# A change to a kernel

A Trainium2 kernel in raw Bass. Each change is traced through the code before it is run; then its result is given, and at the end why.

## The inputs

From the reference program:

~~~python
kernel_name = 'mk_gnn_ffn_d2_gnn_r32_0a91ad'
~~~

The reference program's inputs, by name, type and shape:

~~~text
x: float32 [3125, 256]
src: int32 [50000]
dst: int32 [50000]
edge_type_16: int32 [50000]
L0_gnn_W_self: float32 [3, 256, 256]
L0_gnn_W_neigh: float32 [3, 256, 256]
L0_gnn_bias: float32 [3, 256]
L0_ffn_gamma: float32 [256]
L0_ffn_beta: float32 [256]
L0_ffn_Wr: float32 [256, 8]
L0_ffn_br: float32 [8]
L0_ffn_W1: float32 [8, 256, 512]
L0_ffn_b1: float32 [8, 512]
L0_ffn_W2: float32 [8, 512, 256]
L0_ffn_b2: float32 [8, 256]
L1_gnn_relvectors: float32 [16, 256]
L1_gnn_w_ih: float32 [768, 256]
L1_gnn_w_hh: float32 [768, 256]
L1_gnn_b_ih: float32 [768]
L1_gnn_b_hh: float32 [768]
L1_ffn_gate_w: float32 [256, 16]
L1_ffn_gate_b: float32 [16]
L1_ffn_w1: float32 [16, 256, 512]
L1_ffn_b1: float32 [16, 512]
L1_ffn_w2: float32 [16, 512, 256]
L1_ffn_b2: float32 [16, 256]
L1_ffn_gamma: float32 [256]
L1_ffn_beta: float32 [256]
~~~

## The kernel

This version passes the check below. Parts that the changes do not touch are left out, as marked.

~~~python
from contextlib import ExitStack
import numpy as np
import concourse.bass as bass
from concourse import mybir
F32 = mybir.dt.float32
F16 = mybir.dt.float16
I32 = mybir.dt.int32
ALU = mybir.AluOpType
ACT = mybir.ActivationFunctionType
AX = mybir.AxisListType
P = 128
N_NODES = 3125
D = 256
# ... lines 14 to 16 left out
NT = -(-N_NODES // P)
NP = NT * P
LAST = N_NODES - (NT - 1) * P
REL_ROW = -(-LAST // 32) * 32
EROWS = 80
ECOLS = N_EDGES // EROWS
BLOCK = 125
KB = ECOLS // BLOCK
# ... lines 25 to 43 left out
BANK = 512
# ... lines 45 to 52 left out
def max_tiles(experts):
    return 2 * NP // P + experts
# ... lines 55 to 62 left out
        def sem(name):
            self.held.append(self.nc.alloc_semaphore(tag + name))
            return self.held[-1]
# ... lines 66 to 68 left out
def tile_loop(engine, step, n=2, ahead=0, behind=0):
    first = max(1, -(-behind // n))
    whole = (NT - ahead) // n
    for t in range(first * n):
        step(t // n, t % n)
    with engine.Fori(first, whole) as k:
        for b in range(n):
            step(k, b)
    for t in range(whole * n, NT):
        step(t // n, t % n)
def past(t):
    return isinstance(t, int) and t >= NT
def early(t):
    return isinstance(t, int) and t < 0
def rows(t):
    return bass.ds(t * P, P)
def used_rows(t, whole=False):
    return slice(0, REL_ROW) if isinstance(t, int) and t == NT - 1 and not whole else slice(0, P)
def tile_of(a, t):
    return a[:, bass.ds(t, 1), :].rearrange("p a d -> p (a d)")
# ... lines 89 to 94 left out
def build_counts(nc, ins, cst, dr):
    with ExitStack() as ctx:
        sb = lambda n, s, d=F32: ctx.enter_context(nc.sbuf_tensor(n, s, d))
        sem = cst.semaphores.stage("graph_")
        pb = lambda n: ctx.enter_context(nc.psum_tensor(n, [P, BANK], F32))
# ... lines 100 to 115 left out
        first = sb("first", [EROWS, KB])
        block_no, block_i = sb("block_no", [P, WG]), sb("block_i", [P, WG], I32)
        inside, begin, begin_i = sb("inside", [P, WG]), sb("begin", [P, WG]), sb("begin_i", [P, WG], I32)
        key_row, key_place, key_rel, key_node = (sb(f"key_{n}", [P, NWIN], F16) for n in ("row", "place", "rel", "node"))
# ... lines 120 to 125 left out
        zeros = sb("zeros", [P, D])
# ... lines 127 to 137 left out
        consts, slow_consts, zeroed, filled = sem("consts"), sem("slow_consts"), sem("zeroed"), sem("filled")
# ... lines 139 to 162 left out
        with nc.Block() as block:
            @block.sync
            def _(sp):
# ... lines 166 to 171 left out
                sp.wait_ge(zeroed, 1)
                load_layer(sp, ins, cst, 0)
                for g in range(WG):
# ... lines 175 to 183 stand in the diff
                    out, pattern, base=base, channel_multiplier=step, allow_small_or_imprecise_dtypes=True)
                nc.gpsimd.memset(tail[:], TAG + (NOWHERE << 16)).then_inc(padded, 1)
                iota(base[:], [[WIN, NWIN]])
                iota(limit[:], [[WIN * P, WG]], step=WIN)
# ... lines 188 to 192 left out
                iota(row_no[:], [[1, P], [0, SUB]])
                iota(place_no[:], [[1, PLACES], [0, SUB]]).then_inc(consts, 1)
# ... lines 195 to 197 left out
                for g in range(WG):
                    pool.indirect_dma_start(rows_at[:, g, :], None, blocks, bass.IndirectOffsetOnAxis(
                        ap=block_i[:, g:g + 1], axis=0)).then_inc(rows_loaded[g], 16)
                for g in range(WG):
                    if g < 2:
                        pool.wait_ge(begin_ready, g + 1)
                    pool.indirect_dma_start(edges[:, g, :], None, dr.packed, bass.IndirectOffsetOnAxis(
                        ap=begin_i[:, g:g + 1], axis=0)).then_inc(edges_loaded[g], 16)
# ... lines 206 to 220 left out
                iota(cell_no[:], [[1, SLOW_S * SLOW_N]]).then_inc(slow_consts, 1)
                pool.wait_ge(bank_done, ALL_MOVED)
                nc.gpsimd.memset(cst.counts[:, :, STEPS * WSTEP * WIN:NP], 0.0).then_inc(padded, 1)
            @block.vector
            def _(dve):
                shr, shl, both, either = (ALU.logical_shift_right, ALU.logical_shift_left, ALU.bitwise_and, ALU.bitwise_or)
                nc.vector.memset(zeros[:], 0.0).then_inc(zeroed, 1)
# ... lines 228 to 327 left out
                edge, node, tile_no, rel, row, u, low_u, key, node_key, tile_off = (x.bitcast(F32) for x in words_of[0:10])
# ... lines 329 to 334 left out
                def slow_step(block, t, c, k):
# ... lines 336 to 381 left out
                    nc.vector.tensor_scalar(is_cell_rel[:, 0:N_REL], cell_no[here, 0:N_REL], rel, None, ALU.is_equal).then_inc(slow_hot, 1)
# ... lines 383 to 390 left out
                dve.sem_inc(slow_finished, 1)
# ... lines 392 to 400 left out
            def _(pe):
# ... lines 402 to 446 left out
                nc.tensor.matmul(ps_small[:, MISSED_COL:MISSED_COL + 1], cst.ones[:], missed[:, 0:1], start=True, stop=True,
                                 skip_group_check=True).then_inc(summed, 1)
# ... lines 449 to 457 left out
                def slow_step(block, t, c, k):
                    pe.wait_ge(slow_hot, k + 1)
                    nc.tensor.matmul(ps[0][:, 0:SLOW_S * SLOW_N], is_cell_row, is_cell, start=True, stop=True, skip_group_check=True)
                    nc.tensor.matmul(ps[1][REST_ROWS, 0:SLOW_N], is_cell_rel, is_cell_node, start=True, stop=True,
                                     skip_group_check=True).then_inc(slow_done, 1)
# ... lines 463 to 502 left out
def project(nc, ins, cst, dr, layer, source, parts):
    norm = layer == 0
    with ExitStack() as ctx:
        tag = f"proj{layer}_"
        sb = lambda n, s, d=F32: ctx.enter_context(nc.sbuf_tensor(tag + n, s, d))
        sem = cst.semaphores.stage(tag)
        weights, bias, w_loaded = cst.layer_weights, cst.layer_bias, cst.layer_loaded
        w_count = 16 * LAYER_LOADS * (layer + 1)
        B = 4
        h = [sb(f"h{b}", [P, D]) for b in range(B)]
        hn = [sb(f"hn{b}", [P, D]) for b in range(2)] if norm else h
        hT = [sb(f"hT{b}", [P, KD, P]) for b in range(2)]
        rest = [sb(f"rest{b}", [P, D]) for b in range(2)]
# ... lines 516 to 525 left out
        loop = lambda engine, step, ahead=3: tile_loop(engine, step, n=B, ahead=ahead, behind=2)
        with nc.Block() as block:
            @block.sync
            def _(sp):
                def load(t, b):
                    sp.dma_start(h[b][:], source[rows(t), :]).then_inc(h_loaded[b], 16)
# ... lines 532 to 634 left out
def aggregate(nc, ins, cst, dr, tag, parts, target, relu=False, residual=None, relations=False, mixture=None,
              next_layer=None):
    with ExitStack() as ctx:
        sb = lambda n, s, d=F32: ctx.enter_context(nc.sbuf_tensor(tag + n, s, d))
        pair = lambda n, s, d=F32: [sb(f"{n}{b}", s, d) for b in range(2)]
        bank = lambda n, s: [ctx.enter_context(nc.psum_tensor(tag + f"{n}{b}", s, F32)) for b in range(2)]
        sem = cst.semaphores.stage(tag)
        own, total, out = pair("own", [P, D]), pair("total", [P, D]), pair("out", [P, D])
        ps = bank("ps", [P, 2 * D])
        loaded = [sem(f"loaded{b}") for b in range(2)]
        stored = [sem(f"stored{b}") for b in range(2)]
        summed, taken, ready = sem("summed"), sem("taken"), sem("ready")
        if mixture is not None:
            E, router, router_bias, gamma, beta, logit = mixture
# ... lines 649 to 656 left out
            normed, turned, xT_ready, scored, logit_ready = (sem("normed"), sem("turned"), sem("xT_ready"),
                                                             sem("scored"), sem("logit_ready"))
        per_tile = 1 + (residual is not None)
        loop = lambda engine, step: tile_loop(engine, step, ahead=2, behind=3 if mixture is not None else 0)
        with nc.Block() as block:
            @block.sync
            def _(sp):
                def load(t, b):
                    sp.dma_start(own[b][:], dr.own[rows(t), :]).then_inc(loaded[b], 16)
                    if residual is not None:
                        sp.dma_start(before[b][:], residual[rows(t), :]).then_inc(loaded[b], 16)
# ... lines 668 to 695 left out
            def _(pe):
# ... lines 697 to 701 left out
                def score(u, b):
                    pe.wait_ge(w_loaded, 64)
                    pe.wait_ge(xT_ready, u + 1)
# ... lines 705 to 709 left out
                def step(k, b):
                    t = k * 2 + b
                    if not at_start(k):
                        pe.wait_ge(taken, t - 1)
# ... lines 714 to 729 left out
            def _(act):
                def copy_turned(u, b):
                    act.wait_ge(turned, u + 1)
                    nc.scalar.copy(xT[b][:], ps_t[b][:]).then_inc(xT_ready, 1)
# ... lines 734 to 746 left out
            def _(dve):
                def token(u, b, stores):
# ... lines 749 to 758 left out
                def keep_logit(u, b):
                    dve.wait_ge(scored, u + 1)
                    nc.vector.tensor_tensor(tile_of(logit, u), ps_l[b][:, 0:E], bias[:], ALU.add).then_inc(logit_ready, 1)
                def step(k, b):
# ... lines 763 to 768 left out
                    if relations:
                        nc.vector.scalar_tensor_tensor(out[b][:], ps[b][:, D:2 * D], 1.0 / LO_SCALE, total[b][:],
                                                       ALU.mult, ALU.add).then_inc(taken, 1)
                        return
                    nc.vector.scalar_tensor_tensor(total[b][:], ps[b][:, D:2 * D], 1.0 / LO_SCALE, total[b][:],
                                                   ALU.mult, ALU.add).then_inc(taken, 1)
                    dve.drain()
                    dve.wait_ge(loaded[b], (k + 1) * (16 * per_tile))
# ... lines 777 to 784 left out
                    last.then_inc(ready, 1)
# ... lines 786 to 797 left out
                if mixture is not None:
                    dve.sem_inc(logit_ready, 2)
# ... lines 800 to 804 left out
def score_rows(nc, cst, dr, tag, x, stats, E, router, router_bias, tokens, logit, beta):
    with ExitStack() as ctx:
        sb = lambda n, s, d=F32: ctx.enter_context(nc.sbuf_tensor(tag + n, s, d))
        bank = lambda n, s: [ctx.enter_context(nc.psum_tensor(tag + f"{n}{b}", s, F32)) for b in range(2)]
        sem = cst.semaphores.stage(tag)
        weights, bias = sb("router", [P, KD, E]), sb("bias", [P, E])
        dev, inv = sb("dev", [P, NT]), sb("inv", [P, NT])
        B = 4
# ... lines 813 to 818 left out
        turned, xT_ready, scored, logit_ready = sem("turned"), sem("xT_ready"), sem("scored"), sem("logit_ready")
        loop = lambda engine, step: tile_loop(engine, step, n=B, behind=B)
        with nc.Block() as block:
            @block.sync
            def _(sp):
# ... lines 824 to 826 left out
                def step(k, b):
                    t = k * B + b
                    sp.wait_ge(kept, t + 1)
                    sp.dma_start(dr.tokens[rows(t), :], tile_of(tokens, t)).then_inc(stored, 16)
# ... lines 831 to 833 left out
            def _(pe):
                pe.wait_ge(w_loaded, 32)
                def score(u, b):
                    pe.wait_ge(xT_ready, u + 1)
# ... lines 838 to 853 left out
            def _(act):
                nc.scalar.preload_act_table(ACT.Sqrt)
                nc.scalar.activation(dev[:], stats[:, :, 1], ACT.Sqrt, bias=cst.eps[:]).then_inc(std_ready, 1)
                def step(k, b):
                    t = k * B + b
                    act.wait_ge(turned, t + 1)
                    nc.scalar.copy(xT[b % 2][:], ps_t[b % 2][:]).then_inc(xT_ready, 1)
                    nc.scalar.copy(tile_of(tokens, t), xn[b][:]).then_inc(kept, 1)
                loop(act, step)
            @block.vector
            def _(dve):
                dve.sem_inc(logit_ready, 2)
# ... lines 866 to 869 left out
                def keep_logit(u, b):
                    dve.wait_ge(scored, u + 1)
                    nc.vector.tensor_tensor(tile_of(logit, u), ps_l[b][:, 0:E], bias[:], ALU.add).then_inc(logit_ready, 1)
                def step(k, b):
# ... lines 874 to 877 left out
                    nc.vector.tensor_scalar(xn[b][:], tile_of(x, t), stats[:, bass.ds(t, 1), 0], inv[:, bass.ds(t, 1)],
                                            ALU.subtract, ALU.mult).then_inc(normed, 1)
# ... lines 880 to 892 left out
def route(nc, cst, dr, tag, E, logit, plan, expert_weights):
    with ExitStack() as ctx:
        sb = lambda n, s, d=F32: ctx.enter_context(nc.sbuf_tensor(tag + n, s, d))
        sem = cst.semaphores.stage(tag)
        pb = lambda n, s: ctx.enter_context(nc.psum_tensor(tag + n, s, F32))
        MT = plan.token.shape[1]
        BITS = P.bit_length() - 1
        HALF = NP // 2
# ... lines 901 to 905 left out
        chosen = [sb(f"chosen{c}", [P, NT, E]) for c in range(2)]
        either = sb("either", [P, NT, E])
        ratio = sb("ratio", [P, NT])
        sums = sb("sums", [P, E, NT])
        upto = sb("upto", [P, E, NT])
        tiles = sb("tiles", [P, E])
        tiles_i = sb("tiles_i", [P, E], I32)
        ends = sb("ends", [P, E])
        ones = sb("ones_e", [P, E])
        base = sb("base", [P, E])
        slot = either
        slot_f = [sb(f"slot_f{c}", [P, NT]) for c in range(2)]
        slot_part = [[sb(f"slot_part{c}_{i}", [P, NT], I32) for i in range(2)] for c in range(2)]
        slot_at = [[sb(f"slot_at{c}_{i}", [P, NT], F16) for i in range(2)] for c in range(2)]
# ... lines 920 to 927 stand in the diff
        token_ready = sem("token_ready")
        with nc.Block() as block:
            @block.sync
# ... lines 931 to 941 left out
            def _(pe):
                pe.wait_ge(picked, 1)
                flat = either[:].rearrange("p t e -> p (t e)")
                nc.tensor.matmul(ps_rank[:, 0:NT * E], cst.before[:], flat, start=True, stop=True)
                nc.tensor.matmul(ps_sum[:, 0:NT * E], cst.ones[:], flat, start=True, stop=True).then_inc(ranked, 1)
# ... lines 947 to 954 stand in the diff
                dve.wait_ge(consts, 1)
                wide = lambda a: a.unsqueeze(2).to_broadcast([P, NT, E])
                for c in range(2):
                    nc.vector.tensor_reduce(top[c][:], logit[:], AX.X, ALU.max)
                    dve.drain()
                    nc.vector.tensor_tensor(key[:], logit[:], wide(top[c][:]), ALU.is_equal)
                    dve.drain()
                    nc.vector.scalar_tensor_tensor(key[:], key[:], -100.0, expert_no[:], ALU.mult, ALU.add)
# ... lines 963 to 965 left out
                    nc.vector.tensor_tensor(chosen[c][:], key[:], wide(least[:]), ALU.is_equal)
# ... lines 967 to 970 left out
                nc.vector.tensor_tensor(either[:], chosen[0][:], chosen[1][:], ALU.add).then_inc(picked, 1)
# ... lines 972 to 999 left out
                to_all = lambda a, n: a.unsqueeze(1).to_broadcast([P, n, NT])
                dve.wait_ge(numbered, 1)
                for c in range(2):
                    nc.vector.tensor_tensor(key[:], slot[:], chosen[c][:], ALU.mult)
# ... lines 1004 to 1006 left out
                    nc.vector.tensor_copy(plan.slot[c][:], slot_f[c][:])
                    dve.drain()
                    nc.vector.tensor_scalar(slot_part[c][0][:], plan.slot[c][:], P - 1, None, ALU.bitwise_and)
                    nc.vector.tensor_scalar(slot_part[c][1][:], plan.slot[c][:], BITS, None, ALU.logical_shift_right)
                    dve.drain()
                    for i in range(2):
                        nc.vector.tensor_copy(slot_at[c][i][:], slot_part[c][i][:])
# ... lines 1014 to 1023 stand in the diff
                nc.vector.tensor_scalar(least[:], ratio[:], 1.0, None, ALU.add)
                dve.drain()
                nc.vector.reciprocal(plan.weight[0][:], least[:])
# ... lines 1027 to 1033 stand in the diff
                                                                         allow_small_or_imprecise_dtypes=True)
                iota(expert_no[:], [[0, NT], [1, E]], 0)
                nc.gpsimd.memset(ones[:], 1.0)
                nc.gpsimd.memset(first_of[:], 1.0)
# ... lines 1038 to 1043 stand in the diff
                    pool.indirect_dma_start(expert_weights.fetched[b][:], None, dr.tokens, bass.IndirectOffsetOnAxis(
                        ap=plan.token[:, b:b + 1], axis=0)).then_inc(expert_weights.fetch_done[b], 16)
def open_experts(ctx, nc, cst, tag, experts, w1, w2, b1, buffers):
    weights = Weights()
    sb = lambda n, s: ctx.enter_context(nc.sbuf_tensor(tag + n, s, F32))
    sem = cst.semaphores.stage(tag)
    weights.up = [sb(f"up{b}", [P, KD, HID]) for b in range(buffers)]
    weights.down = [sb(f"down{b}", [P, KH, D]) for b in range(buffers)]
    weights.b1, weights.b1_rows, weights.b1_loaded = b1, sb("b1_rows", [experts * KH, P]), sem("b1_loaded")
    weights.fetched, weights.fetch_done = [sb(f"fetched{b}", [P, D]) for b in range(2)], [sem(f"fetch_done{b}") for b in range(2)]
    weights.loaded = [sem(f"w_loaded{b}") for b in range(buffers)]
    weights.w1, weights.w2, weights.buffers, weights.experts = w1, w2, buffers, experts
    return weights
def load_expert(sp, weights, e, b):
    sp.dma_start(weights.up[b][:], weights.w1[bass.ds(e, 1)].rearrange("a (k p) h -> p (a k) h", p=P)).then_inc(
        weights.loaded[b], 16)
    sp.dma_start(weights.down[b][:], weights.w2[bass.ds(e, 1)].rearrange("a (k p) d -> p (a k) d", p=P)).then_inc(
        weights.loaded[b], 16)
def run_experts(nc, cst, dr, tag, weights, b2, function, plan):
    with ExitStack() as ctx:
        sb = lambda n, s, d=F32: ctx.enter_context(nc.sbuf_tensor(tag + n, s, d))
        sem = cst.semaphores.stage(tag)
        pb = lambda n, s: ctx.enter_context(nc.psum_tensor(tag + n, s, F32))
        E, B = weights.experts, weights.buffers
        up, down, w_loaded = weights.up, weights.down, weights.loaded
        b1_rows, b1_loaded = weights.b1_rows, weights.b1_loaded
        b1_col = sb("b1_col", [P, E * KH])
        b2_all = sb("b2_all", [P, E, D])
# ... lines 1072 to 1087 stand in the diff
                plan.bounds[0:1, bass.ds(e, 1), :].rearrange("p e c -> p (e c)"), engines=[engine.engine],
                min_val=0, max_val=most)
            return start, nc.s_assert_within(end, 1, most, skip_runtime_bounds_check_because="an expert has a tile")
        def expert_loop(engine, step):
            with engine.Fori(0, E // B) as k:
                for b in range(B):
                    step(k * B + b, k, b, *bounds(engine, k * B + b))
# ... lines 1095 to 1132 stand in the diff
                nc.tensor.transpose(ps_b[:, 0:E * KH], b1_rows[:], cst.ident[0:E * KH, 0:E * KH]).then_inc(b1_turned, 1)
                def turn(q):
                    pe.wait_ge(x_ready, q + 1)
                    for c in range(KD):
                        last = nc.tensor.transpose(ps_x[:, c, :], x[:, c * P:(c + 1) * P], cst.ident[:])
                    last.then_inc(x_turned, 1)
                turn(0)
                def step(e, k, b, start, end):
                    with pe.Fori(start, end) as q:
                        pe.wait_ge(w_loaded[b], k * 32 + 32)
                        pe.wait_ge(xT_ready, q + 1)
# ... lines 1144 to 1149 left out
                        pe.wait_ge(y_ready, q + 1)
                        for c in range(KH):
                            if c % 2 == 0:
                                pe.wait_ge(hT_ready, q * KH + (c + 2))
                            last = nc.tensor.matmul(ps_y[:, 0:D], hT[:, c, :], down[b][:, c, :],
# ... lines 1155 to 1160 stand in the diff
                act.wait_ge(b1_turned, 1)
                nc.scalar.copy(b1_col[:], ps_b[:, 0:E * KH])
                act.drain()
                def step(e, k, b, start, end):
                    with act.Fori(start, end) as q:
                        for c in range(KH):
                            act.wait_ge(h_ready, q * KH + (c + 1))
                            nc.scalar.activation(hT[:, c, :], ps_h[c][:, 0:P], function,
                                                 bias=b1_col[:, bass.ds(e * KH + c, 1)]).then_inc(hT_ready, 1)
                expert_loop(act, step)
            @block.vector
            def _(dve):
                dve.sem_inc(y_ready, 1)
                dve.wait_ge(x_turned, 2)
                nc.vector.tensor_copy(xT[:], ps_x[:]).then_inc(xT_ready, 1)
                dve.wait_ge(b2_loaded, 16)
                def step(e, k, b, start, end):
                    with dve.Fori(start, end) as q:
                        dve.wait_ge(x_turned, q + 3)
# ... lines 1180 to 1188 stand in the diff
    with ExitStack() as ctx:
        sb = lambda n, s, d=F32: ctx.enter_context(nc.sbuf_tensor(tag + n, s, d))
        pair = lambda n, s, d=F32: [sb(f"{n}{b}", s, d) for b in range(2)]
        sem = cst.semaphores.stage(tag)
        B = 4
        y = [[sb(f"y{b}_{c}", [P, D]) for c in range(2)] for b in range(B)]
        mixed, out, small = pair("mixed", [P, D]), pair("out", [P, D]), pair("small", [P, 10])
        got = [sem(f"got{b}") for b in range(B)]
        stored = [sem(f"stored{b}") for b in range(2)]
        var_ready, std_ready, taken = sem("var_ready"), sem("std_ready"), sem("taken")
        begun, inverted = sem("begun"), sem("inverted")
        if final:
# ... lines 1201 to 1208 stand in the diff
            vectors = sb("vectors", [P, D])
            v_loaded, cleared = sem("v_loaded"), sem("cleared")
            v_hi_ready, v_rest_ready = sem("v_hi_ready"), sem("v_rest_ready")
        loop = lambda engine, step: tile_loop(engine, step, n=B, ahead=2, behind=2)
        buffer = lambda k, b: (k * 2 + b // 2, b % 2)
        with nc.Block() as block:
            @block.sync
            def _(sp):
# ... lines 1217 to 1244 stand in the diff
                    sp.wait_ge(stored[b], 16 * uses(b))
                    if not final:
                        sp.wait_ge(hn_stored[b], 16 * uses(b))
            @block.gpsimd
# ... lines 1249 to 1265 stand in the diff
                def split(u, b):
                    act.wait_ge(normed, u + 1)
                    live = used_rows(u)
                    nc.scalar.copy(tile_of(parts, u)[live, 0:D], hn[b % 2][live, :]).then_inc(hi_ready, 1)
                def low(u, b):
                    act.wait_ge(rest_ready, u + 1)
                    live = used_rows(u)
                    nc.scalar.activation(tile_of(parts, u)[live, D:2 * D], rest[b % 2][live, :], ACT.Copy,
# ... lines 1274 to 1295 left out
            def _(dve):
                if final:
                    dve.wait_ge(w_loaded, 16)
                def norm_of(u, use, b):
                    mean, inv = small[b][:, 6:7], small[b][:, 9:10]
                    if final:
                        nc.vector.scalar_tensor_tensor(normal[b][:], mixed[b][:], mean, scale[:], ALU.subtract,
                                                       ALU.mult).then_inc(centred, 1)
                    else:
                        if not early(u - 2):
                            dve.wait_ge(hn_stored[b], use * 16)
                        nc.vector.tensor_scalar(hn[b][:], out[b][:], mean, inv, ALU.subtract, ALU.mult).then_inc(normed, 1)
# ... lines 1308 to 1310 left out
                def last_of(u, use, b):
                    if not early(u - 2):
                        dve.wait_ge(stored[b], use * 16)
                    nc.vector.scalar_tensor_tensor(out[b][:], normal[b][:], small[b][:, 9:10], tile_of(base, u), ALU.mult,
                                                   ALU.add).then_inc(ready, 1)
                def remain(u, b):
# ... lines 1317 to 1319 left out
                    nc.vector.tensor_tensor(rest[b][:], hn[b][:], tile_of(parts, u)[:, 0:D], ALU.subtract).then_inc(rest_ready, 1)
                def step(k, b):
                    t = k * B + b
# ... lines 1323 to 1334 stand in the diff
                        inverse_of(t - 1, before_d)
                        if final:
                            norm_of(t - 1, before_use, before_d)
                    whole = mixed if final else out
                    if not final and not early(t - 2):
                        dve.wait_ge(stored[d], use * 16)
                    dve.wait_ge(begun, t + 1)
                    nc.vector.scalar_tensor_tensor(whole[d][:], y[b][1][:], plan.weight[1][:, bass.ds(t, 1)], mixed[d][:],
                                                   ALU.mult, ALU.add).then_inc(taken, 1)
                    if behind:
# ... lines 1345 to 1350 left out
                    dve.wait_ge(taken, t + 1)
# ... lines 1352 to 1357 left out
                u, use, d = NT - 1, (NT - 1) // 2, (NT - 1) % 2
# ... lines 1359 to 1373 left out
def gru(nc, ins, cst, dr, sums, states, source, result, stats):
    G = 3 * D
    GC = G // P
    with ExitStack() as ctx:
        sb = lambda n, s, d=F32: ctx.enter_context(nc.sbuf_tensor("gru_" + n, s, d))
        sem = cst.semaphores.stage("gru_")
        pb = lambda n, s: ctx.enter_context(nc.psum_tensor("gru_" + n, s, F32))
        B = 4
# ... lines 1382 to 1386 left out
        before = [sb(f"before{b}", [P, D]) for b in range(B)]
# ... lines 1388 to 1394 left out
        taken = [sb(f"taken{b}", [P, D]) for b in range(2)]
# ... lines 1396 to 1406 left out
        loaded = [sem(f"loaded{b}") for b in range(B)]
        turned, xT_ready, product = sem("turned"), sem("xT_ready"), sem("product")
        pre_ready, gate_ready, cand_ready, new_ready, used = (sem("pre_ready"), sem("gate_ready"), sem("cand_ready"),
                                                             sem("new_ready"), sem("used"))
        loop = lambda engine, step: tile_loop(engine, step, n=B, ahead=1)
        with nc.Block() as block:
            @block.sync
            def _(sp):
# ... lines 1415 to 1418 left out
                def step(k, b):
# ... lines 1420 to 1422 left out
                    sp.dma_start(x[b][0][:], sums[rows(t), :]).then_inc(loaded[b], 16)
                    sp.dma_start(x[b][1][:], states[rows(t), :]).then_inc(loaded[b], 16)
                    sp.dma_start(before[b][:], source[rows(t), :]).then_inc(loaded[b], 16)
                loop(sp, step)
            @block.tensor
            def _(pe):
# ... lines 1429 to 1439 left out
                def turn(b, loads):
                    pe.wait_ge(loaded[b], loads * 48)
# ... lines 1442 to 1445 left out
                def step(k, b):
# ... lines 1447 to 1449 left out
                    pe.wait_ge(xT_ready, t + 1)
# ... lines 1451 to 1464 left out
            def _(act):
# ... lines 1466 to 1469 left out
                def copy_turned(t, d):
                    act.wait_ge(turned, t + 1)
                    nc.scalar.copy(xT[d][:], ps_t[d][:]).then_inc(xT_ready, 1)
# ... lines 1473 to 1485 left out
            def _(dve):
# ... lines 1487 to 1504 left out
                def step(k, b):
# ... lines 1506 to 1511 left out
                    dve.sem_inc(pre_ready, 1)
# ... lines 1513 to 1516 left out
                    dve.wait_ge(loaded[b], (k + 1) * 48)
# ... lines 1518 to 1520 left out
                    nc.vector.tensor_scalar(taken[d][:], gate[d][:, D:2 * D], -1.0, 1.0, ALU.mult, ALU.add)
                    nc.vector.tensor_tensor(kept[d][:], kept[d][:], before[b][:], ALU.add).then_inc(used, 1)
                loop(dve, step)
                dve.drain()
                finish(NT - 1, (NT - 1) % 2)
def four_blocks(nc, ins, out):
    scratch = lambda n, r, c=D: nc.dram_tensor(n, [r, c], F32, kind="Internal").ap()
    dr = Scratch()
    dr.x0, dr.x1, dr.x2 = (scratch(f"x{i}", NP) for i in range(3))
# ... lines 1530 to 1536 stand in the diff
        cst.semaphores = Semaphores(nc)
        cst.ident, cst.ones, cst.before = sb("ident", [P, P]), sb("ones", [P, P]), sb("before", [P, P])
        cst.lo_scale, cst.eps = sb("lo_scale", [P, D]), sb("eps", [P, 1])
        with ExitStack() as graph:
            gb = lambda n, s, d=F32: graph.enter_context(nc.sbuf_tensor(n, s, d))
            cst.counts = gb("counts", [P, NT, NP], F16)
            cst.inv_deg = gb("inv_deg", [P, NT])
            E0 = ins["L0_ffn_Wr"].shape[1]
            logit0 = gb("logit0", [P, NT, E0])
            with ExitStack() as gnn:
                layers = lambda n, s: gnn.enter_context(nc.sbuf_tensor(n, s, F32))
                cst.layer_weights, cst.layer_bias = layers("layer_weights", [P, KD, 2 * D]), layers("layer_bias", [P, D])
                cst.layer_loaded = cst.semaphores.stage("layer_")("loaded")
                build_counts(nc, ins, cst, dr)
                with nc.sbuf_tensor("parts", [P, NT, 2 * D], F16) as parts:
# ... lines 1552 to 1558 left out
                                           logit0) if last else None)
            def plan_for(stack, tag, experts):
                pb = lambda n, s, d=F32: stack.enter_context(nc.sbuf_tensor(tag + n, s, d))
                plan = Plan()
# ... lines 1563 to 1569 stand in the diff
                cst.semaphores.clear()
                with ExitStack() as matrices:
                    weights = open_experts(matrices, nc, cst, "experts0_", E0, ins["L0_ffn_W1"], ins["L0_ffn_W2"],
                                           ins["L0_ffn_b1"], 2)
                    route(nc, cst, dr, "route0_", E0, logit0, plan, weights)
                    run_experts(nc, cst, dr, "experts0_", weights, ins["L0_ffn_b2"], ACT.Gelu, plan)
                with nc.sbuf_tensor("parts_rel", [P, NT, 2 * D], F16) as parts:
                    combine(nc, cst, dr, "combine0_", plan, source=dr.x1, target=dr.x2, parts=parts, normed_out=dr.hn,
                            relvectors=ins["L1_gnn_relvectors"])
                    aggregate(nc, ins, cst, dr, "agg_rel_", parts, dr.red, relations=True)
        E1 = ins["L1_ffn_gate_w"].shape[1]
        x3, stats3 = sb("x3", [P, NT, D]), sb("x3_stats", [P, NT, 2])
        gru(nc, ins, cst, dr, dr.red, dr.hn, dr.x2, x3, stats3)
        with ExitStack() as mix:
            plan = plan_for(mix, "mix1_", E1)
            tokens = mix.enter_context(nc.sbuf_tensor("tokens1", [P, NT, D], F32))
# ... lines 1586 to 1608 left out
~~~

## The check

Each version is built for the chip and then run in the instruction-level simulator with its race detector on. The run must end, and the outputs must be finite and agree with the reference within bounds. A version can fail by a data race, a semaphore race, a deadlock, NaN or inf, wrong values, a read of memory that it has not written, or a refusal by the build. The simulator fills memory that was never written with NaN and refuses most reads of bytes that still belong to an earlier tile.

## Change 1, to the kernel above

~~~diff
--- before.py
+++ after.py
@@ -175,9 +175,7 @@
                     sp.wait_ge(edges_loaded[g], 16)
                 sp.dma_start(dr.x0[0:N_NODES, :], ins["x"]).then_inc(filled, 16)
                 sp.dma_start(dr.x0[N_NODES:NP, :], zeros[0:NP - N_NODES, :]).then_inc(filled, 16)
-                with sp.Fori(0, dr.slots.shape[0] // P) as q:
-                    sp.dma_start(dr.slots[rows(q), :], zeros[:]).then_inc(filled, 16)
-                sp.wait_ge(filled, 16 * (2 + dr.slots.shape[0] // P))
+                sp.wait_ge(filled, 16 * 2)
             @block.gpsimd
             def _(pool):
                 iota = lambda out, pattern, base=0, step=0: nc.gpsimd.iota(
@@ -920,8 +918,10 @@
         number = sb("number", [P, P, NT], F16)
         token_no = sb("token_no", [P, NT], F16)
         at_place = sb("at_place", [P, P, NT], F16)
-        token_at = sb("token_at", [P, MT, NT], F16)
-        ps_rank, ps_sum, ps_token = pb("ps_rank", [P, BANK]), pb("ps_sum", [P, BANK]), pb("ps_token", [P, BANK])
+        token_at = sb("token_at", [P, 2, MT, NT], F16)
+        taken, kind, spare_row = sb("taken", [P, MT]), sb("kind", [P, MT]), sb("spare_row", [P, 1])
+        ps_rank, ps_sum = pb("ps_rank", [P, BANK]), pb("ps_sum", [P, BANK])
+        ps_token = [pb(f"ps_token{c}", [P, BANK]) for c in range(2)]
         consts, numbered = sem("consts"), sem("numbered")
         gap_ready, exp_ready, picked, ranked, placed, tokens_known = (
             sem("gap_ready"), sem("exp_ready"), sem("picked"), sem("ranked"), sem("placed"), sem("tokens_known"))
@@ -947,8 +947,9 @@
                 for c in range(2):
                     pe.wait_ge(placed, c + 1)
                     for t in range(NT):
-                        last = nc.tensor.matmul(ps_token[:, 0:MT], at_place[:, :, t], token_at[:, :, t],
-                                                start=c == 0 and t == 0, stop=c == 1 and t == NT - 1, skip_group_check=True)
+                        last = nc.tensor.matmul(ps_token[c][:, 0:2 * MT], at_place[:, :, t],
+                                                token_at[:, :, :, t].rearrange("p i m -> p (i m)"),
+                                                start=t == 0, stop=t == NT - 1, skip_group_check=True)
                     last.then_inc(tokens_known, 1)
             @block.vector
             def _(dve):
@@ -1014,10 +1015,10 @@
                     dve.drain()
                     if c > 0:
                         dve.wait_ge(tokens_known, c)
-                    nc.vector.tensor_tensor(token_at[:], number[:, 0:MT, :], to_all(slot_at[c][1][:], MT), ALU.is_equal)
+                    nc.vector.tensor_tensor(token_at[:, 1], number[:, 0:MT, :], to_all(slot_at[c][1][:], MT), ALU.is_equal)
                     nc.vector.tensor_tensor(at_place[:], number[:], to_all(slot_at[c][0][:], P), ALU.is_equal)
                     dve.drain()
-                    nc.vector.tensor_tensor(token_at[:], token_at[:], to_all(token_no[:], MT), ALU.mult)
+                    nc.vector.tensor_tensor(token_at[:, 0], token_at[:, 1], to_all(token_no[:], MT), ALU.mult)
                     dve.drain()
                     dve.sem_inc(placed, 1)
                 dve.wait_ge(exp_ready, 1)
@@ -1027,7 +1028,19 @@
                 dve.drain()
                 nc.vector.tensor_tensor(plan.weight[1][:], plan.weight[0][:], ratio[:], ALU.mult)
                 dve.wait_ge(tokens_known, 2)
-                nc.vector.tensor_scalar(plan.token[:], ps_token[:, 0:MT], float(HALF), None, ALU.add).then_inc(token_ready, 1)
+                nc.vector.tensor_copy(taken[:], ps_token[0][:, 0:MT])
+                dve.drain()
+                nc.vector.tensor_tensor(taken[:], ps_token[1][:, 0:MT], taken[:], ALU.add)
+                dve.drain()
+                nc.vector.tensor_scalar(plan.token[:], taken[:], float(HALF), None, ALU.add).then_inc(token_ready, 1)
+                nc.vector.tensor_copy(kind[:], ps_token[0][:, MT:2 * MT])
+                dve.drain()
+                nc.vector.scalar_tensor_tensor(kind[:], ps_token[1][:, MT:2 * MT], 2.0, kind[:], ALU.mult, ALU.add)
+                dve.drain()
+                nc.vector.scalar_tensor_tensor(taken[:], kind[:], float(NP), taken[:], ALU.mult, ALU.add)
+                nc.vector.tensor_scalar(kind[:], kind[:], 0.0, spare_row[:, 0:1], ALU.is_equal, ALU.mult)
+                dve.drain()
+                nc.vector.scalar_tensor_tensor(plan.row[:], taken[:], float(HALF - NP), kind[:], ALU.add, ALU.add)
             @block.gpsimd
             def _(pool):
                 iota = lambda out, pattern, step, base=0: nc.gpsimd.iota(out, pattern, base=base, channel_multiplier=step,
@@ -1038,6 +1051,7 @@
                 pool.drain()
                 nc.gpsimd.memset(first_of[:, :, 0:1], 0.0).then_inc(consts, 1)
                 iota(token_no[:], [[P, NT]], 1, -HALF)
+                iota(spare_row[:], [[0, 1]], 1, 3 * NP - HALF)
                 iota(number[:], [[1, P], [0, NT]], 0).then_inc(numbered, 1)
                 pool.wait_ge(token_ready, 1)
                 for b in range(2):
@@ -1072,16 +1086,17 @@
         fetched, fetch_done = weights.fetched, weights.fetch_done
         x, x_ready = sb("x", [P, D]), sem("x_ready")
         index_ready, fetch_begun = sem("index_ready"), sem("fetch_begun")
-        index = [sb(f"index{b}", [P, 1], I32) for b in range(2)]
+        index, row = ([sb(f"{n}{b}", [P, 1], I32) for b in range(2)] for n in ("index", "row"))
         xT = sb("xT", [P, KD, P])
         hT = sb("hT", [P, KH, P])
-        y = sb("y", [P, D])
+        y = sb("y", [P, 2, D])
         ps_x, ps_y, ps_b = pb("ps_x", [P, KD, P]), pb("ps_y", [P, BANK]), pb("ps_b", [P, BANK])
         ps_h = [pb(f"ps_h{c}", [P, BANK]) for c in range(KH)]
         b1_turned, b2_loaded = sem("b1_turned"), sem("b2_loaded")
         x_turned, xT_ready = sem("x_turned"), sem("xT_ready")
         h_ready, hT_ready, y_product, y_ready = sem("h_ready"), sem("hT_ready"), sem("y_product"), sem("y_ready")
-        y_stored, y_free = sem("y_stored"), sem("y_free")
+        y_stored, y_free = [sem(f"y_stored{b}") for b in range(2)], sem("y_free")
+        row_ready, store_begun = sem("row_ready"), sem("store_begun")
         most = max_tiles(E)
         def bounds(engine, e):
             _, (start, end) = nc.values_load_multi_w_load_instructions(
@@ -1095,38 +1110,52 @@
         with nc.Block() as block:
             @block.sync
             def _(sp):
-                def store_tiles(e):
-                    start, end = bounds(sp, e)
-                    with sp.Fori(start, end) as q:
-                        sp.wait_ge(y_ready, q + 2)
-                        sp.dma_start(dr.slots[rows(q), :], y[:]).then_inc(y_stored, 16)
-                        sp.wait_ge(y_stored, (q + 1) * 16)
-                        sp.sem_inc(y_free, 1)
-                sp.sem_inc(y_free, 1)
+                def pass_tiles(e):
+                    _, end = bounds(sp, e)
+                    sp.wait_ge(y_ready, end + 1)
                 sp.dma_start(b2_all[:], b2.partition_broadcast(P)).then_inc(b2_loaded, 16)
                 with sp.Fori(0, E // B - 1) as k:
                     for b in range(B):
-                        store_tiles(k * B + b)
+                        pass_tiles(k * B + b)
                         load_expert(sp, weights, k * B + (b + B), b)
-                for b in range(B):
-                    store_tiles(E - B + b)
             @block.gpsimd
             def _(pool):
                 total = pool.value_load(plan.bounds[0:1, E - 1, 1:2], min_val=1, max_val=most)
                 pool.sem_inc(x_turned, 1)
-                with pool.Fori(0, total // 2 + 1) as k:
+                pool.sem_inc(y_free, 2)
+                def fetch(k, b):
+                    pool.wait_ge(fetch_done[b], k * 16 + 16)
+                    pool.wait_ge(x_turned, k * 2 + (b + 1))
+                    nc.gpsimd.tensor_copy(index[b][:], plan.token[:, bass.ds(k * 2 + (b + 2), 1)]).then_inc(index_ready, 1)
+                    nc.gpsimd.tensor_copy(x[:], fetched[b][:]).then_inc(x_ready, 1)
+                    pool.wait_ge(index_ready, k * 2 + (b + 1))
+                    pool.wait_ge(x_ready, k * 2 + (b + 1))
+                    pool.sem_inc(fetch_begun, 1)
+                    pool.indirect_dma_start(fetched[b][:], None, dr.tokens, bass.IndirectOffsetOnAxis(
+                        ap=index[b][:], axis=0)).then_inc(fetch_done[b], 16)
+                def store(k, b):
+                    pool.wait_ge(y_ready, k * 2 + (b + 2))
+                    nc.gpsimd.tensor_copy(row[b][:], plan.row[:, bass.ds(k * 2 + b, 1)]).then_inc(row_ready, 1)
+                    pool.wait_ge(row_ready, k * 2 + (b + 1))
+                    pool.sem_inc(store_begun, 1)
+                    pool.indirect_dma_start(dr.chosen, bass.IndirectOffsetOnAxis(ap=row[b][:], axis=0), y[:, b, :],
+                                            None).then_inc(y_stored[b], 16)
+                for b in range(2):
+                    fetch(0, b)
+                for b in range(2):
+                    fetch(1, b)
+                    store(0, b)
+                pairs = nc.s_assert_within((total + 1) // 2 + 1, 3, most // 2 + 2,
+                                           skip_runtime_bounds_check_because="an expert has a tile")
+                with pool.Fori(2, pairs) as k:
                     for b in range(2):
-                        pool.wait_ge(fetch_done[b], k * 16 + 16)
-                        pool.wait_ge(x_turned, k * 2 + (b + 1))
-                        nc.gpsimd.tensor_copy(index[b][:], plan.token[:, bass.ds(k * 2 + (b + 2), 1)]).then_inc(index_ready, 1)
-                        nc.gpsimd.tensor_copy(x[:], fetched[b][:]).then_inc(x_ready, 1)
-                        pool.wait_ge(index_ready, k * 2 + (b + 1))
-                        pool.wait_ge(x_ready, k * 2 + (b + 1))
-                        pool.sem_inc(fetch_begun, 1)
-                        pool.indirect_dma_start(fetched[b][:], None, dr.tokens, bass.IndirectOffsetOnAxis(
-                            ap=index[b][:], axis=0)).then_inc(fetch_done[b], 16)
+                        fetch(k, b)
+                        pool.wait_ge(y_stored[b], k * 16 - 16)
+                        pool.sem_inc(y_free, 1)
+                        store(k - 1, b)
                 for b in range(2):
-                    pool.wait_ge(fetch_done[b], (total // 2) * 16 + 32)
+                    pool.wait_ge(y_stored[b], pairs * 16 - 16)
+                    pool.wait_ge(fetch_done[b], pairs * 16 + 16)
             @block.tensor
             def _(pe):
                 pe.wait_ge(b1_loaded, 16)
@@ -1155,6 +1184,7 @@
                                                     start=c == 0, stop=c == KH - 1)
                         last.then_inc(y_product, 1)
                 expert_loop(pe, step)
+                pe.sem_inc(x_turned, 2)
             @block.scalar
             def _(act):
                 nc.scalar.preload_act_table(function)
@@ -1180,9 +1210,12 @@
                         nc.vector.tensor_copy(xT[:], ps_x[:]).then_inc(xT_ready, 1)
                         dve.wait_ge(y_product, q + 1)
                         dve.wait_ge(y_free, q + 1)
-                        nc.vector.tensor_tensor(y[:], ps_y[:, 0:D], b2_all[:, bass.ds(e, 1), :].rearrange(
-                            "p a d -> p (a d)"), ALU.add).then_inc(y_ready, 1)
+                        nc.vector.tensor_tensor(y[:, bass.ds(q % 2, 1), :].rearrange("p a d -> p (a d)"), ps_y[:, 0:D],
+                                                b2_all[:, bass.ds(e, 1), :].rearrange("p a d -> p (a d)"),
+                                                ALU.add).then_inc(y_ready, 1)
                 expert_loop(dve, step)
+                dve.drain()
+                dve.sem_inc(y_ready, 1)
 def combine(nc, cst, dr, tag, plan, source=None, target=None, parts=None, normed_out=None, relvectors=None, tokens=None,
             base=None, gamma=None, output=None):
     final = output is not None
@@ -1201,8 +1234,8 @@
             normal, scale, w_loaded = pair("normal", [P, D]), sb("gamma", [P, D]), sem("w_loaded")
             centred, ready = sem("centred"), sem("ready")
         else:
-            x, hn, rest = pair("x", [P, D]), pair("hn", [P, D]), pair("rest", [P, D])
-            loaded = [sem(f"loaded{b}") for b in range(2)]
+            x = [sb(f"x{b}", [P, D]) for b in range(B)]
+            hn, rest = pair("hn", [P, D]), pair("rest", [P, D])
             hn_stored = [sem(f"hn_stored{b}") for b in range(2)]
             normed, hi_ready, rest_ready, lo_ready = sem("normed"), sem("hi_ready"), sem("rest_ready"), sem("lo_ready")
             rels = slice(REL_ROW, REL_ROW + N_REL)
@@ -1217,28 +1250,33 @@
                 if final:
                     sp.dma_start(scale[:], gamma.partition_broadcast(P)).then_inc(w_loaded, 16)
                 def load(t, b):
-                    sp.dma_start(x[b % 2][:], source[rows(t), :]).then_inc(loaded[b % 2], 16)
+                    if not final:
+                        sp.dma_start(x[b][:], source[rows(t), :]).then_inc(got[b], 16)
+                    for c in range(2):
+                        sp.dma_start(y[b][c][:], dr.chosen[bass.ds(c * NP + t * P, P), :]).then_inc(got[b], 16)
                 def store_normed(u, b):
                     sp.wait_ge(normed, u + 1)
                     sp.dma_start(normed_out[rows(u), :], hn[b % 2][:]).then_inc(hn_stored[b % 2], 16)
                 def step(k, b):
                     t = k * B + b
-                    sp.wait_ge(ready if final else taken, t + 1)
+                    sp.wait_ge(taken, t + 1)
+                    if not past(t + B):
+                        load(t + B, b)
+                    if final:
+                        sp.wait_ge(ready, t + 1)
                     if not final:
                         sp.dma_start(target[rows(t), :], out[b % 2][:]).then_inc(stored[b % 2], 16)
-                        if not past(t + 2):
-                            load(t + 2, b)
                         if not early(t - 1):
                             store_normed(t - 1, b + 1)
                     elif past(t + 1):
                         sp.dma_start(output[t * P:N_NODES, :], out[b % 2][0:LAST, :]).then_inc(stored[b % 2], 16)
                     else:
                         sp.dma_start(output[rows(t), :], out[b % 2][:]).then_inc(stored[b % 2], 16)
+                for b in range(B):
+                    load(b, b)
                 if not final:
-                    load(0, 0)
-                    load(1, 1)
                     sp.dma_start(vectors[rels, :], relvectors).then_inc(v_loaded, 16)
-                loop(sp, step)
+                tile_loop(sp, step, n=B, ahead=B, behind=2)
                 if not final:
                     store_normed(NT - 1, NT - 1)
                 for b in range(2):
@@ -1249,17 +1287,6 @@
             def _(pool):
                 if not final:
                     nc.gpsimd.memset(parts[REL_ROW:P, NT - 1, :], 0.0).then_inc(cleared, 1)
-                def gather(t):
-                    if t >= B:
-                        pool.wait_ge(taken, t - B + 1)
-                    for c in range(2):
-                        pool.indirect_dma_start(y[t % B][c][:], None, dr.slots, bass.IndirectOffsetOnAxis(
-                            ap=plan.slot[c][:, t:t + 1], axis=0)).then_inc(got[t % B], 16)
-                gather(0)
-                gather(1)
-                for t in range(NT):
-                    if t + 2 < NT:
-                        gather(t + 2)
             @block.scalar
             def _(act):
                 nc.scalar.preload_act_table(ACT.Sqrt)
@@ -1323,12 +1350,9 @@
                     use, d = buffer(k, b)
                     behind = not early(t - 1)
                     before_use, before_d = buffer(k, b - 1) if b > 0 else buffer(k - 1, B - 1)
-                    dve.wait_ge(got[b], k * 32 + 32)
-                    if final:
-                        start = tile_of(tokens, t)
-                    else:
-                        dve.wait_ge(loaded[d], use * 16 + 16)
-                        start = x[d][:]
+                    loads = 32 if final else 48
+                    dve.wait_ge(got[b], k * loads + loads)
+                    start = tile_of(tokens, t) if final else x[b][:]
                     nc.vector.scalar_tensor_tensor(mixed[d][:], y[b][0][:], plan.weight[0][:, bass.ds(t, 1)], start,
                                                    ALU.mult, ALU.add).then_inc(begun, 1)
                     if behind:
@@ -1530,7 +1554,7 @@
     dr.h1, dr.h2 = scratch("h1", NP), scratch("h2", NP)
     dr.own, dr.hn, dr.red = scratch("own", NP), scratch("hn", NP), scratch("red", NP)
     dr.packed = nc.dram_tensor("packed", [N_EDGES + 2 * P, 1], I32, kind="Internal").ap()
-    dr.tokens, dr.slots = scratch("tokens", NP), scratch("slots", max_tiles(16) * P)
+    dr.tokens, dr.chosen = scratch("tokens", NP), scratch("chosen", 2 * NP + P)
     with ExitStack() as ctx:
         sb = lambda n, s, d=F32: ctx.enter_context(nc.sbuf_tensor(n, s, d))
         cst = Resident()
@@ -1563,7 +1587,7 @@
                 plan.weight = [pb(f"weight{c}", [P, NT]) for c in range(2)]
                 plan.slot = [pb(f"slot{c}", [P, NT], I32) for c in range(2)]
                 plan.bounds = pb("bounds", [1, experts, 2], I32)
-                plan.token = pb("token", [P, max_tiles(experts) + 4], I32)
+                plan.token, plan.row = (pb(n, [P, max_tiles(experts) + 6], I32) for n in ("token", "row"))
                 return plan
             with ExitStack() as mix:
                 plan = plan_for(mix, "mix0_", E0)
~~~

### Trace

1. Hunks in order.
- Counts: drops the zero fill of `dr.slots`; `filled` is awaited at 32.
- Route buffers: `token_at` becomes [P, 2, MT, NT]; `taken`, `kind`, `spare_row` are new; `ps_token` becomes two banks.
- Route PE: one group per c, 2*MT columns.
- Route DVE: `token_at[:, 1]` is the match, `token_at[:, 0]` match times token; the tail makes `plan.token` and `plan.row`.
- Route Pool: iota of `spare_row`.
- Experts: `row`, two-part `y`, `y_stored[b]`, `row_ready`, `store_begun`; SP only reloads weights; Pool fetches and scatters to `dr.chosen`; PE adds 2 to `x_turned`; DVE drains and adds 1 to `y_ready`.
- Combine: four `x` buffers, plain loads on SP, gathers removed, counts of 48 or 32.
- Scratch and plan: `chosen` has 2*NP+P rows; `token` and `row` have max_tiles+6 columns.

2. Constants: NT = 25, NP = 3200, HALF = 1600. With 16 experts, MT = 50+16+6 = 72, so 2*MT = 144 columns, inside 512 fp32 of a bank. Each c has its own bank and starts at t == 0, so neither clears the other's bits. Four PSUM tensors in route fit eight banks. Each DVE instruction takes one PSUM input: the sum copies `ps_token[0]` to `taken` first, then adds. Legal.

3. Row arithmetic. Choice 0 of node n: token n-1600, kind 1, `taken` = n+1600, plus HALF-NP = -1600 gives n. Choice 1: n+3200. Empty place: `taken` = 0, `kind` = 8000+p, result 6400+p, the last row being 6527 in a tensor of 6528. The fp16 tokens lie within ±1600 and are exact. The 32-bit values are small integers. The rewrite of `kind` follows its reader with no drain, and each read after a write has a drain. The values hold.

4. Who writes `spare_row` before DVE reads it? Pool's iota precedes `number`, whose completion raises `numbered`. Each Q7 core finishes its share of one before the next, so `dve.wait_ge(numbered, 1)` covers it.

5. Are all rows that combine loads written? Rows c*3200+n for all n below 3200 each come from one slot, padding nodes included, since the route arrays span all NT tiles. The spare rows are never loaded. The lost zero fill is not needed.

6. Pool counts. Route's fetches leave `fetch_done[b]` at 16. Prologue: fetch tiles 0, 1, then 2, store 0, fetch 3, store 1. Fetch 2 needs `x_turned` 3, raised by turn(1) in PE trip 0; store 0 needs `y_ready` 2, after DVE tile 0; fetch 3 needs 4, turn(2). Trip k=2: fetch 4 waits `fetch_done[0]` at 48 (three done) and `x_turned` 5, turn(3) in PE trip 2. Then `y_stored[0]` reaches 16, `y_free` becomes 3, DVE tile 2 may write half 0, `y_ready` becomes 4, and store(1, 0) passes. PE trip 3 wants `y_ready` 4, already given. No cycle.

7. End, T even, say 56: pairs = 29, fetches reach tile 57, needing `x_turned` 58 = T+2, which turn(T) gives. T odd, 57: pairs = 30, fetches reach tile 59 and need 60 = T+3; PE's extra 2 gives 61. Store of tile 57 needs `y_ready` 59 = 1+57+1. Final waits: each `y_stored[b]` has pairs-1 stores, 16*pairs-16; each `fetch_done[b]` has pairs+1. Both met. Token index reaches T+4, within most+6.

8. Reuse of `y`, `row`, `index`. `store(k - 1, b)` rewrites `row[b]` after `y_stored[b]` shows store(k-2, b) landed. The same wait frees the half of `y`. Only one store per semaphore is in flight. `index[b]` is rewritten after `fetch_done[b]`. Closed.

9. What does `pe.sem_inc(x_turned, 2)` follow? It has no drain, unlike DVE's. The Trainium skill's PSUM page says a sequencer increment waits only for dispatch of earlier matmuls. DVE copies into `xT` right after its `x_turned` wait, so turn(q+1) should stand after the trip's first matmuls, though those lines are left out. Then `hT_ready` does not cover turn(T), and a wait for T+2 could be met by T+1+2 with turn(T) unfinished. DVE's last `ps_x` copy and Pool's fetch of tile T+1, which writes `x`, both use that wait. In time, the ACT passes give turn(T) ample room, so the bad order is only formal.

10. Do two scatters touch the same DRAM bytes? `store(k, 0)` and `store(k, 1)` are issued with no wait on the other's `y_stored`. Live rows are distinct. Empty places of partition p always go to row 6400+p, in any tile. With T odd, tile T is all spare, and its partner T-1 is the last expert's final tile, normally partly empty: both write, for instance, row 6527. The skill's DMA page says two DMAs on one queue are not ordered in their writes. Single-tile experts side by side would give the same overlap. The values there are never used, but the two writes to the same DRAM bytes are unordered.

11. Combine. `tile_loop(sp, step, n=B, ahead=B, behind=2)`: whole = 21//4 = 5, in-loop loads reach tile 23, tile 20 loads 24, later ones are `past`. Each reload follows `taken` t+1, whose instruction follows `begun`, so `x[b]` and both `y[b]` are free. `got[b]` at 48k+48 is the full count of three loads, or 32k+32 of two. In the final form, `ready` for t comes in DVE's step t+1, whose load was issued four tiles ahead. No stall.

12. Space in combine0 with 8 experts: counts 160000, parts 25600, combine 8192+2048+2048+80+4096+4096+1024 = 21584, residents 2564, inv_deg 100, logit0 800, plan 200+200+64+512. Total 211624 bytes, about 211800 with padding, against about 212800. It fits, narrowly. Route's total cannot be formed, lines being left out.

13. Weighing. Values, counts and buffer reuse hold. Two orderings are not closed: spare rows written by two scatters in flight, and PE's undrained increment. The first is met in printed lines when the tile count is odd, or always if the detector takes the whole destination. The forecast is a data race on `dr.chosen`, with real uncertainty about whether the detector orders one queue's scatters.

Verdict before the run: it fails with a data race (chance of passing: 47 in 100).

### Result

The version failed with a semaphore race.

~~~text
SemaphoreRace: PE (I-6148) increments semaphore 119:experts0_x_turned from 55 to 57 and is not ordered after DVE (I-6417)'s wait for it >= 55, which can be met by PE (I-6130) (incremented it to 55) and also by this update: on hardware the wait may pass after either.
~~~

## Trying a fix

Step 9 found it. Here T is 53: `turn(T)` raises `x_turned` to 55, DVE's last wait asks for `q + 3` = 55, and undrained `pe.sem_inc(x_turned, 2)` makes it 57. A drain on PE orders the extra increment after the counted ones without needing another semaphore.

~~~diff
--- before.py
+++ after.py
@@ -1185,4 +1185,5 @@
                         last.then_inc(y_product, 1)
                 expert_loop(pe, step)
+                pe.drain()
                 pe.sem_inc(x_turned, 2)
             @block.scalar
~~~

With the drain, every transpose has raised `x_turned` before the update to 57, so a wait for 55 cannot be met early. DVE's closing increment of `y_ready` already has a drain. No count or space changes, and PE waits only for its own work, so no deadlock appears. The remaining risk is step 10: 53 is odd, so tiles 52 and 53 both scatter to spare rows, which the first message may have hidden. Chance of passing: 55 in 100.

The patched version failed with a data race.

~~~text
RaceCondition: Single-core race (core 0)
WRITE(chosen) without proper synchronization with prior op WRITE(chosen) that updates experts0_y_stored0 to 432, but this WRITE only waited on experts0_y_stored0 >= 416 since its last clear or decrement (1 increments before that are not counted). Both are SDMA packets (numbered per (queue, engine) ring, over the whole run, in the order their producers registered them): prior is packet #119 on SWDGE queue 0 (qPoolDynamic) engine 12; current is packet #121 on SWDGE queue 0 (qPoolDynamic) engine 12: same ring (engine 12), but no packet from #119 up to (not including) #121 carries DMB or WB, and a [cut]
[cut]
~~~

### A second try, on top of the first

The first fault is gone; the scatter overlap of step 10, which it hid, now shows. `y_stored[0]` reaches 432 = 27 * 16 with the store of tile 52. The current write has counted only 416, the wait before that store, so it is the store of tile 53, issued on `y_stored[1]`'s wait alone. With T = 53, tile 53 holds only empty places, and `spare_row` gives partition p row 6400+p in every tile, so both scatters write the same rows. One ring, here engine 12, does not order write after write; the message is cut after that. The repair can separate the rows of two stores in flight. Only stores of opposite column parity overlap, so one spare row per partition and parity is enough, and it keeps both stores in flight where an extra wait would serialize them.

~~~diff
--- before.py
+++ after.py
@@ -920,5 +920,5 @@
         at_place = sb("at_place", [P, P, NT], F16)
         token_at = sb("token_at", [P, 2, MT, NT], F16)
-        taken, kind, spare_row = sb("taken", [P, MT]), sb("kind", [P, MT]), sb("spare_row", [P, 1])
+        taken, kind, spare_row = sb("taken", [P, MT]), sb("kind", [P, MT]), sb("spare_row", [P, 2])
         ps_rank, ps_sum = pb("ps_rank", [P, BANK]), pb("ps_sum", [P, BANK])
         ps_token = [pb(f"ps_token{c}", [P, BANK]) for c in range(2)]
@@ -1039,6 +1039,9 @@
                 dve.drain()
                 nc.vector.scalar_tensor_tensor(taken[:], kind[:], float(NP), taken[:], ALU.mult, ALU.add)
-                nc.vector.tensor_scalar(kind[:], kind[:], 0.0, spare_row[:, 0:1], ALU.is_equal, ALU.mult)
-                dve.drain()
+                dve.drain()
+                by_half = kind[:].rearrange("p (m i) -> p m i", i=2)
+                for b in range(2):
+                    nc.vector.tensor_scalar(by_half[:, :, b], by_half[:, :, b], 0.0, spare_row[:, b:b + 1], ALU.is_equal, ALU.mult)
+                    dve.drain()
                 nc.vector.scalar_tensor_tensor(plan.row[:], taken[:], float(HALF - NP), kind[:], ALU.add, ALU.add)
             @block.gpsimd
@@ -1052,5 +1055,5 @@
                 nc.gpsimd.memset(first_of[:, :, 0:1], 0.0).then_inc(consts, 1)
                 iota(token_no[:], [[P, NT]], 1, -HALF)
-                iota(spare_row[:], [[0, 1]], 1, 3 * NP - HALF)
+                iota(spare_row[:], [[P, 2]], 1, 3 * NP - HALF)
                 iota(number[:], [[1, P], [0, NT]], 0).then_inc(numbered, 1)
                 pool.wait_ge(token_ready, 1)
@@ -1556,5 +1559,5 @@
     dr.own, dr.hn, dr.red = scratch("own", NP), scratch("hn", NP), scratch("red", NP)
     dr.packed = nc.dram_tensor("packed", [N_EDGES + 2 * P, 1], I32, kind="Internal").ap()
-    dr.tokens, dr.chosen = scratch("tokens", NP), scratch("chosen", 2 * NP + P)
+    dr.tokens, dr.chosen = scratch("tokens", NP), scratch("chosen", 2 * NP + 2 * P)
     with ExitStack() as ctx:
         sb = lambda n, s, d=F32: ctx.enter_context(nc.sbuf_tensor(n, s, d))
~~~

Even columns now send empty places to rows 6400 to 6527 and odd columns to 6528 to 6655, the last of 6656 rows. Stores of equal parity are separated by `y_stored[b]`, so no two in flight share a row. `spare_row` grows by 4 bytes per partition. The split needs an even MT, 56 plus the expert count, hence an even expert count. A fault in combine or in the second mixture could still be hidden. Chance of passing: 77 in 100.

The patched version passed the check.

The first run confirms that the drain ended the `x_turned` report; the last confirms the spare-row split, untried on a chip. Both cure their faults: one orders PE's addition behind the counted transposes, the other separates rows of stores in flight. The price is 128 more rows in `dr.chosen` and an even MT. `y_ready` needs no mending, since `dve.drain()` stands before its last increment.

## Why change 1 failed

The rule for a wait for at least a count: an increment that it did not count is safe when ordered after the wait, or after the increments that the wait counted. The first run bears out the second form, since a drain alone ended the report and PE still waits for nothing from DVE there. Before the change the only additions to `x_turned` after Pool's first were carried by the transposes themselves, which complete in program order.

The second fault has its own rule: in one ring a later write is not ordered after an earlier write, so two scatters in flight need disjoint rows or a wait. Before the change each tile went to its own `rows(q)` of `dr.slots`, and SP awaited `y_stored` after each store.

On a chip the PSUM page lets a sequencer increment fire while matmuls are in flight, so 54 + 2 could release DVE before turn(53) lands. Whether the time ever allows it is not run, and the place of the turn is not printed, so harm is unclear.

The trace in hindsight. Step 9 reached the pair: it said a wait for T+2 "could be met by T+1+2 with turn(T) unfinished". It then dismissed this as "only formal" because ACT gives "ample room". Elapsed time orders nothing for a checker of semaphore races. The doubt did not hang on the parity of the tile count, as the overlap at the end of the stores did, so step 13 should have ranked it above the scatter overlap.

Step 7 used the extra 2 only to show that the last fetch is released, and did not ask which other waits it could meet. Its `y_ready` count of 1+57+1 holds: DVE's drain puts that last increment behind the ones that Pool's wait for T+1 counted, so it is no twin of the fault.

Step 10 was right as well. The run after the drain reported that overlap, at the odd last tile that the step had picked out.

To carry over. When a change adds a tail increment to release one engine's extra trip, list every engine's last waits on that semaphore and require that the increment is ordered after each wait or after the increments which that wait counted. A drain can show the second where the counted increments are the engine's own or already ordered before it; likely timing shows neither.
